# A change to a kernel

A Trainium2 kernel in raw Bass. Each change is traced through the code before it is run; then its result is given, and at the end why.

## The inputs

From the reference program:

~~~python
kernel_name = 'mk_xattn_ffn_d1_seqx_r8_26cd4e'
~~~

The reference program's inputs, by name, type and shape:

~~~text
x: float32 [8, 128, 128]
ctx_1024: float32 [8, 77, 128]
L0_xattn_wq: float32 [128, 128]
L0_xattn_wk: float32 [128, 128]
L0_xattn_wv: float32 [128, 128]
L0_xattn_wproj: float32 [128, 128]
L0_ffn_gate_w: float32 [32, 128]
L0_ffn_gate_bias: float32 [32]
L0_ffn_expert_gate: float32 [32, 64, 128]
L0_ffn_expert_up: float32 [32, 64, 128]
L0_ffn_expert_down: float32 [32, 128, 64]
L0_ffn_shared_gate: float32 [128, 128]
L0_ffn_shared_up: float32 [128, 128]
L0_ffn_shared_down: float32 [128, 128]
~~~

## The kernel

This version passes the check below.

~~~python
from contextlib import ExitStack
import concourse.bass as bass
from concourse import mybir
ALU = mybir.AluOpType
ACT = mybir.ActivationFunctionType
AX = mybir.AxisListType
F32 = mybir.dt.float32
I32 = mybir.dt.int32
BF16 = mybir.dt.bfloat16
F16 = mybir.dt.float16
P = 128
D = 128
B, S, SKV = 8, 128, 77
NH, HD = 16, 8
HALVES = 2
BH = B // HALVES * NH
TOK = B // HALVES * S
KV = B // HALVES * SKV
RR = S // NH
RL = TOK // P
C = D // HD
NKEY = SKV * C
CH = 4
CB = 2
CHUNKS = BH // (CH * CB)
NT = HALVES * CHUNKS
BUF = 3
NE = 32
NG = 4
TOPK = 8
PAIRS = NE // 2
UNITS = PAIRS + 1
ROUTED_SCALING = 2.5
EPS = 1e-5
XSCALE = 4096.0
WSCALE = 16384.0
SCALE = float(HD) ** -0.5
LN4096 = 8.317766166719343
PARTS = 3
ROWS = PARTS * PARTS * HD
VC = 3 * HD + 1
def block_kernel(nc, x, ctxT, wattn, gwT, gbias, eg, eu, ed, cf32, cbf16, cf16, csel, out):
    kd = nc.dram_tensor("kd", (HALVES, PARTS, HD, C, KV), BF16).ap()
    vd = nc.dram_tensor("vd", (B, HD, C, SKV), F32).ap()
    qd = nc.dram_tensor("qd", (HALVES, PARTS, HD, C, TOK), BF16).ap()
    od = nc.dram_tensor("od", (HALVES, C, RR, HD, BH), F32).ap()
    with ExitStack() as ctx:
        def sb(name, shape, dt=F32):
            return ctx.enter_context(nc.sbuf_tensor(name, shape, dt))
        def sem(name):
            return ctx.enter_context(nc.semaphore(name))
        x_sb = sb("x_sb", [P, HALVES, RL, D])
        ctx_sb = sb("ctx_sb", [P, HALVES, KV])
        wat = sb("wat", [P, 4, D])
        gw = sb("gw", [P, NE])
        gb = sb("gb", [P, NE])
        egu = sb("egu", [P, 2, UNITS, P])
        eds = sb("eds", [P, UNITS, P])
        VS = eds[0:B * HD].rearrange("p u m -> p (u m)")[:, 0:NKEY].rearrange("p (c n) -> p c n", c=C)
        cf = sb("cf", [P, P + NG * NG])
        cb = sb("cb", [P, P + CH * SKV], BF16)
        ch = sb("ch", [P, P], F16)
        sel = sb("sel", [3 * NE, PAIRS, P], BF16)
        identf = cf[:, 0:P]
        lower = cf[:, P:P + NG * NG]
        identb = cb[:, 0:P]
        maskneg = cb[:, P:P + CH * SKV]
        wall = sb("wall", [P, 2])
        wpow = sb("wpow", [P, 2])
        wfac = sb("wfac", [P, 2])
        winv = sb("winv", [P, 2])
        wh = sb("wh", [P, 2, UNITS * P], F16)
        wl = sb("wl", [P, 2, UNITS * P], F16)
        wmax = sb("wmax", [P, 2])
        wabs = wl[:, :, :].rearrange("p k n -> p (k n)").bitcast(F32)
        wsc = egu[:, :, :, :].rearrange("p k u m -> p k (u m)")
        stats = sb("stats", [P, HALVES * RL, 6])
        mv = sb("mv", [P, HALVES * RL, 2])
        lnv = sb("lnv", [P, HALVES * RL])
        lni = sb("lni", [P, HALVES * RL], I32)
        lny = sb("lny", [P, HALVES * RL])
        lnt = sb("lnt", [P, HALVES * RL])
        xn = sb("xn", [P, HALVES * RL, D])
        xn2 = xn[:, :, :].rearrange("p (f r) d -> p f r d", f=HALVES)
        y = xn2
        xnT = sb("xnT", [P, HALVES, TOK])
        xn2T = xnT
        xh = sb("xh", [P, HALVES, TOK], F16)
        xl = sb("xl", [P, HALVES, TOK], F16)
        QT = sb("QT", [P, HALVES, PARTS, TOK], BF16)
        KT = sb("KT", [P, HALVES, PARTS, KV], BF16)
        VT = sb("VT", [P, HALVES * KV])
        res = sb("res", [P, HALVES * KV])
        Sm = sb("Sm", [P, BUF, CB, CH, SKV])
        x1 = sb("x1", [P, HALVES, RL, D])
        CT = sb("CT", [P, HALVES, RR, BH])
        vres = CT.rearrange("p f r n -> p f (r n)")
        qres = x1[:, 1].rearrange("p l d -> p (l d)")
        QS = sb("QS", [ROWS, HALVES, C * RR, BH], BF16)
        KS = sb("KS", [P, HALVES, C, KV], BF16)
        P32 = KS[:, 0].rearrange("p c n -> p (c n)").bitcast(F32)[:, 0:BUF * CB * CH * SKV]\
            .rearrange("p (b g i j) -> p b g i j", b=BUF, g=CB, i=CH)
        KR = sb("KR", [ROWS, B, NKEY], BF16)
        VR = sb("VR", [B * HD, NKEY])
        VV = sb("VV", [SKV, B * NH, VC], BF16)
        mx = sb("mx", [P, BUF, CB * CH])
        Ph = sb("Ph", [P, BUF, CB, CH, SKV], F16)
        Pl = sb("Pl", [P, BUF, CB, CH, SKV], F16)
        PT = sb("PT", [SKV, 2, 2, CB * CH * P], F16)
        osum = sb("osum", [P, 2, CB * CH, HD])
        oden = sb("oden", [P, 2, CB * CH])
        On = QT[:, :].rearrange("p f a n -> p (f a n)").bitcast(F32)[:, 0:HALVES * HD * BH]\
            .rearrange("p (f e n) -> p f e n", f=HALVES, e=HD)
        bias12 = sb("bias12", [P, 1])
        wres = sb("wres", [P, RL, NE])
        gs = sb("gs", [P, RL, NE])
        ge = wres
        gsc = sb("gsc", [P, RL, NE])
        th = sb("th", [P, 6, RL * NG * 4])
        grp = sb("grp", [P, RL, NG])
        cmp = sb("cmp", [P, 2, RL, NG, NG])
        gcnt = sb("gcnt", [P, RL, NG])
        msk = sb("msk", [P, RL, NE])
        top8 = sb("top8", [P, RL, 8])
        repl = sb("repl", [P, RL, NE])
        wgt = sb("wgt", [P, RL, NE])
        wsum = sb("wsum", [P, RL])
        w3 = sb("w3", [P, RL, 3, NE], BF16)
        W3T = sb("W3T", [3 * NE, HALVES, TOK], BF16)
        flat = egu[:, :, :, :].rearrange("p k u m -> p (k u m)")
        sg, h1, hw = (flat[:, 2 * TOK * i:2 * TOK * (i + 1)].rearrange("p (b n) -> p b n", b=2) for i in range(3))
        ps = ctx.enter_context(nc.psum_tensor("ps", [P, 8, 512], F32))
        MISC = 7
        s_cf = sem("s_cf")
        s_x = [sem(f"s_x{i}") for i in range(HALVES)]
        s_ctx = sem("s_ctx")
        s_gw = sem("s_gw")
        s_eg = sem("s_eg")
        s_eu = sem("s_eu")
        k_high = sem("k_high")
        k_rest = sem("k_rest")
        k_middle = sem("k_middle")
        s_ed = sem("s_ed")
        s_cb = sem("s_cb")
        consts_set = sem("consts_set")
        k1_ordered = sem("k1_ordered")
        dve = sem("dve")
        wmax_ready = sem("wmax_ready")
        wall_ready = sem("wall_ready")
        wfac_ready = sem("wfac_ready")
        whigh_ready = sem("whigh_ready")
        wlow_ready = sem("wlow_ready")
        xn_ready = sem("xn_ready")
        xnT_psum = sem("xnT_psum")
        xnT_ready = sem("xnT_ready")
        k_psum = sem("k_psum")
        v_psum = sem("v_psum")
        q_psum = sem("q_psum")
        k_split = sem("k_split")
        v_copied = sem("v_copied")
        q_split = sem("q_split")
        k_dram = [sem(f"k_dram{i}") for i in range(HALVES)]
        v_dram = sem("v_dram")
        q_dram = sem("q_dram")
        o_dram = sem("o_dram")
        k_spread = [sem(f"k_spread{i}") for i in range(HALVES)]
        v_spread = sem("v_spread")
        q_spread = [sem(f"q_spread{i}") for i in range(HALVES)]
        c_spread = [sem(f"c_spread{i}") for i in range(HALVES)]
        k_ordered = sem("k_ordered")
        v_ordered = sem("v_ordered")
        vT_psum = sem("vT_psum")
        v_split = sem("v_split")
        v_rest = sem("v_rest")
        v_middle = sem("v_middle")
        scores_ready = sem("scores_ready")
        scores_used = sem("scores_used")
        exps_ready = sem("exps_ready")
        low_ready = sem("low_ready")
        pT_psum = sem("pT_psum")
        pT_high = sem("pT_high")
        pT_low = sem("pT_low")
        pv_ready = sem("pv_ready")
        o_ready = sem("o_ready")
        proj_psum = sem("proj_psum")
        xn2_ready = sem("xn2_ready")
        xn2T_psum = sem("xn2T_psum")
        xn2T_ready = sem("xn2T_ready")
        xlow_ready = sem("xlow_ready")
        logits_psum = sem("logits_psum")
        gscore_ready = sem("gscore_ready")
        w3_ready = sem("w3_ready")
        w3T_psum = sem("w3T_psum")
        w3T_ready = sem("w3T_ready")
        g_psum = sem("g_psum")
        u_psum = sem("u_psum")
        wb_psum = sem("wb_psum")
        silu_ready = sem("silu_ready")
        h_ready = sem("h_ready")
        down_done = sem("down_done")
        y_ready = sem("y_ready")
        s_out = sem("s_out")
        def token_view(t, hf, rh):
            v = t.rearrange("(f n) s d -> f (n s) d", f=HALVES)[hf]
            return v.rearrange("(a h l) d -> h a l d", h=2, l=RL)[rh]
        WN, W_EARLY, W0, WLOW0, LOW_ACT, KEYS_ACT = 8, 1, 2, 6, 6, (0, 1)
        PER_OP, PER_OP_END, PER_OP1 = 6, 3, 4
        POST = {0: dict(proj=10, turn=12, logits=13),
                1: dict(proj=2, turn=7, logits=9, w3=15)}
        block = ctx.enter_context(nc.Block())
        @block.sync
        def _(sp):
            def load_rows(hf):
                for rh in range(2):
                    sp.dma_start(x_sb[64 * rh:64 * rh + 64, hf], token_view(x, hf, rh)).then_inc(s_x[hf], 16)
            load_rows(0)
            sp.dma_start(ctx_sb[:, :, :], ctxT).then_inc(s_ctx, 16)
            sp.dma_start(wat[:, :, :], wattn).then_inc(s_ctx, 16)
            sp.dma_start(cf[:, :], cf32).then_inc(s_cf, 16)
            load_rows(1)
            sp.dma_start(egu[:, 0], eg).then_inc(s_eg, 16)
            sp.dma_start(egu[:, 1], eu).then_inc(s_eu, 16)
            sp.dma_start(cb[:, :], cbf16).then_inc(s_cb, 16)
            sp.dma_start(ch[:, :], cf16).then_inc(s_cb, 16)
            sp.wait_ge(k_split, 1)
            for hf in range(HALVES):
                sp.dma_start(kd[hf].rearrange("a e c n -> (e c) a n"), KT[:, hf]).then_inc(k_dram[hf], 16)
            sp.wait_ge(v_copied, 1)
            sp.dma_start(vd.rearrange("b e c n -> (e c) b n"), VT[:, :]).then_inc(v_dram, 16)
            def spread_keys(hf):
                sp.wait_ge(k_dram[hf], 16)
                for i in range(PARTS):
                    sp.dma_start(KS[PARTS * HD * i:PARTS * HD * (i + 1), hf].rearrange("p c n -> p (c n)"),
                                 kd[hf].rearrange("a e c n -> e a (c n)")).then_inc(k_spread[hf], 16)
            def store_queries(hf):
                sp.wait_ge(q_split, hf + 1)
                sp.dma_start(qd[hf].rearrange("a e c n -> (e c) a n"), QT[:, hf]).then_inc(q_dram, 16)
            def spread_queries(hf):
                sp.wait_ge(q_dram, 16 * (hf + 1))
                sp.dma_start(QS[:, hf].rearrange("p c n -> p (c n)"),
                             qd[hf].rearrange("a e c n -> (a e) (c n)").unsqueeze(1)
                             .broadcast_to([PARTS * HD, PARTS, C * TOK])).then_inc(q_spread[hf], 16)
            spread_keys(0)
            store_queries(0)
            sp.wait_ge(v_dram, 16)
            sp.dma_start(VS, vd.rearrange("b e c n -> (b e) c n")).then_inc(v_spread, 16)
            spread_keys(1)
            spread_queries(0)
            store_queries(1)
            spread_queries(1)
            sp.dma_start(gw[:, :], gwT).then_inc(s_gw, 16)
            sp.dma_start(gb[:, :], gbias.partition_broadcast(P)).then_inc(s_gw, 16)
            sp.dma_start(sel[:, :, :], csel).then_inc(s_gw, 16)
            sp.wait_ge(v_ordered, 1)
            sp.dma_start(eds[:, :, :], ed).then_inc(s_ed, 16)
            for hf in range(HALVES):
                sp.wait_ge(o_ready, CHUNKS * (hf + 1))
                sp.dma_start(od[hf].rearrange("c r e n -> (c r) e n"), On[:, hf]).then_inc(o_dram, 16)
                sp.wait_ge(o_dram, 16 * (hf + 1))
                sp.dma_start(CT[:, hf], od[hf].rearrange("c r e n -> e c r n")).then_inc(c_spread[hf], 16)
            for hf in range(HALVES):
                sp.wait_ge(y_ready, hf + 1)
                for rh in range(2):
                    sp.dma_start(token_view(out, hf, rh), y[64 * rh:64 * rh + 64, hf]).then_inc(s_out, 16)
            sp.wait_ge(s_out, 16 * 2 * HALVES)
        def value_part(bank, k):
            return VV[:, :].rearrange("p (b h) k -> p h b k", h=NH)[:, NH // 2 * bank:NH // 2 * (bank + 1), :, HD * k:HD * (k + 1)]
        def value_rest(bank):
            return vres[0:SKV, bank].rearrange("p (h b e) -> p h b e", h=NH // 2, b=B)
        def evacuate_low(t, engine, copy):
            engine.wait_ge(pT_psum, t + 1)
            if t >= 2:
                engine.wait_ge(pv_ready, t - 1)
            copy(PT[:, t % 2, 1, :].bitcast(F32), ps[0:SKV, 5, :]).then_inc(pT_low, 1)
        @block.gpsimd
        def _(pool):
            nc.gpsimd.memset(bias12[:, :], LN4096).then_inc(consts_set, 1)
            pool.wait_ge(consts_set, 1)
            nc.gpsimd.memset(VV[:, :, VC - 1:VC], 1.0).then_inc(consts_set, 1)
            pool.wait_ge(wmax_ready, 2)
            nc.gpsimd.partition_all_reduce(wall[:, :], wmax[:, :], P, bass.bass_isa.ReduceOp.max).then_inc(wall_ready, 1)
            pool.wait_ge(wall_ready, 1)
            for bank in range(2):
                pool.wait_ge(v_rest, bank + 1)
                nc.gpsimd.tensor_copy(value_part(bank, 1), value_rest(bank)).then_inc(v_middle, 1)
                pool.wait_ge(v_middle, bank + 1)
                nc.gpsimd.tensor_tensor(value_part(bank, 2), value_rest(bank), value_part(bank, 1), ALU.subtract)\
                    .then_inc(v_split, 1)
                pool.wait_ge(v_split, bank + 1)
            pool.wait_ge(k_spread[1], 16 * PARTS)
            for t in range(NT):
                pool.wait_ge(exps_ready, t + 1)
                if t:
                    pool.wait_ge(low_ready, t)
                if t >= BUF:
                    pool.wait_ge(pT_psum, t - BUF + 1)
                nc.gpsimd.tensor_tensor(Pl[:, t % BUF], P32[:, t % BUF], Ph[:, t % BUF], ALU.subtract)\
                    .then_inc(low_ready, 1)
                if t < 6:
                    b, a = 4 + t // 3, 26 * (t % 3)
                    e = min(a + 26, SKV)
                    pool.wait_ge(low_ready, t + 1)
                    nc.gpsimd.tensor_copy(KR[:, b, C * a:C * e].rearrange("p (r c) -> p r c", c=C),
                                          KS[0:ROWS, 1, :, SKV * (b - 4) + a:SKV * (b - 4) + e].rearrange("p c r -> p r c"))\
                        .then_inc(k1_ordered, 1)
                    pool.wait_ge(k1_ordered, t + 1)
                if WLOW0 <= t < WLOW0 + WN:
                    f = t - WLOW0
                    a, b = f * UNITS * P // WN, (f + 1) * UNITS * P // WN
                    pool.wait_ge(whigh_ready, f + 1)
                    pool.wait_ge(low_ready, t + 1)
                    nc.gpsimd.tensor_tensor(wl[:, :, a:b], wsc[:, :, a:b], wh[:, :, a:b], ALU.subtract)\
                        .then_inc(wlow_ready, 1)
                    pool.wait_ge(wlow_ready, f + 1)
        @block.scalar
        def _(act):
            def key_order(batches):
                for b in batches:
                    n = SKV * (b % 4)
                    i = nc.scalar.copy(KR[:, b].rearrange("p (r c) -> p r c", c=C),
                                       KS[0:ROWS, b // 4, :, n:n + SKV].rearrange("p c r -> p r c"))
                i.then_inc(k_ordered, 1)
            def exps(t):
                act.wait_ge(scores_used, t + 1)
                if t >= BUF:
                    act.wait_ge(pT_psum, t - BUF + 1)
                    act.wait_ge(low_ready, t - BUF + 1)
                b = t % BUF
                nc.scalar.activation(Ph[:, b], Sm[:, b], ACT.Exp, bias=bias12[:, 0:1], scale=SCALE)
                nc.scalar.activation(P32[:, b], Sm[:, b], ACT.Exp, bias=bias12[:, 0:1], scale=SCALE)\
                    .then_inc(exps_ready, 1)
            def weights_high(f):
                a, b = f * UNITS * P // WN, (f + 1) * UNITS * P // WN
                for k in range(2):
                    nc.scalar.activation(wh[:, k, a:b], wsc[:, k, a:b], ACT.Copy, scale=wfac[:, k:k + 1])
                    i = nc.scalar.activation(wsc[:, k, a:b], wsc[:, k, a:b], ACT.Copy, scale=wfac[:, k:k + 1])
                i.then_inc(whigh_ready, 1)
            def post(hf, at):
                step = POST[hf]
                if at == step["turn"]:
                    act.wait_ge(xn2T_psum, hf + 1)
                    nc.scalar.copy(xn2T[:, hf], ps[:, MISC, :])
                    nc.scalar.mul(xh[:, hf], ps[:, MISC, :], XSCALE).then_inc(xn2T_ready, 1)
                if at == step["logits"]:
                    act.wait_ge(logits_psum, hf + 1)
                    if hf:
                        act.wait_ge(w3_ready, hf)
                    logits = ps[:, MISC, 0:RL * NE].rearrange("p (r e) -> p r e", e=NE)
                    if hf:
                        nc.scalar.activation(gs[:, :, :], logits, ACT.Sigmoid).then_inc(gscore_ready, 1)
                    else:
                        nc.scalar.activation(ge[:, :, :], logits, ACT.Exp, scale=-1.0).then_inc(gscore_ready, 1)
                if at == step.get("w3", NT):
                    act.wait_ge(w3T_psum, hf + 1)
                    nc.scalar.copy(W3T[:, hf], ps[0:3 * NE, MISC, 0:TOK // 2].bitcast(BF16)).then_inc(w3T_ready, 1)
            act.wait_ge(k_psum, 1)
            nc.scalar.copy(KT[:, :, 0], ps[:, 2:4, 0:KV]).then_inc(k_high, 1)
            act.wait_ge(k_rest, 1)
            nc.scalar.copy(KT[:, :, 1], res[:, :].rearrange("p (f n) -> p f n", f=HALVES)).then_inc(k_middle, 1)
            def magnitudes(k, loaded):
                act.wait_ge(loaded, 16)
                if k:
                    act.wait_ge(wmax_ready, 1)
                nc.scalar.activation(wabs, wsc[:, k], ACT.Abs, accum_out=wmax[:, k:k + 1]).then_inc(wmax_ready, 1)
            def rows_turned(hf):
                act.wait_ge(xnT_psum, hf + 1)
                nc.scalar.copy(xnT[:, hf], ps[:, 3 * hf, :]).then_inc(xnT_ready, 1)
            rows_turned(0)
            act.wait_ge(v_psum, 1)
            nc.scalar.copy(VT[:, :].rearrange("p (f n) -> p f n", f=HALVES), ps[:, 4:6, 0:KV]).then_inc(v_copied, 1)
            magnitudes(0, s_eg)
            magnitudes(1, s_eu)
            act.wait_ge(v_spread, 16)
            nc.scalar.copy(VR[:, :].rearrange("p (r c) -> p r c", c=C), VS.rearrange("p c r -> p r c")).then_inc(v_ordered, 1)
            rows_turned(1)
            act.wait_ge(k_spread[0], 16 * PARTS)
            key_order([2, 3])
            act.wait_ge(wfac_ready, 1)
            for f in range(W_EARLY):
                weights_high(f)
            act.wait_ge(consts_set, 1)
            exps(0)
            for t in range(NT):
                if t + 1 < NT:
                    exps(t + 1)
                act.wait_ge(pT_psum, t + 1)
                if t >= 2:
                    act.wait_ge(pv_ready, t - 1)
                nc.scalar.copy(PT[:, t % 2, 0, :].bitcast(F32), ps[0:SKV, 4, :]).then_inc(pT_high, 1)
                if t >= LOW_ACT:
                    evacuate_low(t, act, nc.scalar.copy)
                if t in KEYS_ACT:
                    act.wait_ge(k_spread[1], 16 * PARTS)
                    key_order([6 + KEYS_ACT.index(t)])
                if 0 <= t - W0 < WN - W_EARLY:
                    weights_high(W_EARLY + t - W0)
                post(0, t)
            for hf in range(HALVES):
                for u in range(UNITS):
                    n = hf * UNITS + u
                    act.wait_ge(g_psum, n + 1)
                    if n >= 2:
                        act.wait_ge(h_ready, n - 1)
                    nc.scalar.activation(sg[:, n % 2], ps[:, n % 2, :], ACT.Silu, scale=winv[:, 0:1]).then_inc(silu_ready, 1)
                    if n == 1:
                        post(0, NT)
                    if hf == 0 and u:
                        post(1, u - 1)
        @block.vector
        def _(v):
            steps = [0]
            def link(ins):
                steps[0] += 1
                ins.then_inc(dve, 1)
                v.wait_ge(dve, steps[0])
            def after(ins):
                steps[0] += 1
                n = steps[0]
                ins.then_inc(dve, 1)
                yield
                v.wait_ge(dve, n)
            def row_stats(tiles):
                n = len(tiles)
                for r in range(n):
                    i = nc.vector.bn_stats(stats[:, r], tiles[r])
                    if r % 2:
                        yield from after(i)
                for r in range(n):
                    i = nc.vector.bn_aggr(mv[:, r], stats[:, r])
                yield from after(i)
                var, guess, y, t = lnv[:, 0:n], lni[:, 0:n], lny[:, 0:n], lnt[:, 0:n]
                yield from after(nc.vector.tensor_scalar(var, mv[:, 0:n, 1], EPS, None, ALU.add))
                yield from after(nc.vector.tensor_scalar(guess, var.bitcast(I32), 1, None, ALU.logical_shift_right))
                yield from after(nc.vector.tensor_scalar(y.bitcast(I32), guess, -1.0, 1597463007.0, ALU.mult, ALU.add))
                for _ in range(3):
                    yield from after(nc.vector.tensor_tensor(t, y, y, ALU.mult))
                    yield from after(nc.vector.scalar_tensor_tensor(out=t, in0=t, scalar=-0.5, in1=var, op0=ALU.mult, op1=ALU.mult))
                    yield from after(nc.vector.scalar_tensor_tensor(out=y, in0=t, scalar=1.5, in1=y, op0=ALU.add, op1=ALU.mult))
            def normalise_row(dst, src, r):
                return nc.vector.tensor_scalar(dst, src, mv[:, r, 0:1], lny[:, r:r + 1], ALU.subtract, ALU.mult)
            def split3(hi, mid, lo, src, tmp, done):
                yield from after(nc.vector.tensor_copy(hi, src))
                yield from after(nc.vector.tensor_tensor(tmp, src, hi, ALU.subtract))
                yield from after(nc.vector.tensor_copy(mid, tmp))
                nc.vector.tensor_tensor(lo, tmp, mid, ALU.subtract).then_inc(done, 1)
                yield
            def keys_split():
                rest = res[:, :].rearrange("p (f n) -> p f n", f=HALVES)
                v.wait_ge(k_high, 1)
                nc.vector.tensor_tensor(rest, ps[:, 2:4, 0:KV], KT[:, :, 0], ALU.subtract).then_inc(k_rest, 1)
                yield
                v.wait_ge(k_middle, 1)
                nc.vector.tensor_tensor(KT[:, :, 2], rest, KT[:, :, 1], ALU.subtract).then_inc(k_split, 1)
                yield
            def values_high(bank):
                v.wait_ge(vT_psum, 1)
                src = ps[0:SKV, 4 + bank, :].rearrange("p (h b e) -> p h b e", h=NH // 2, b=B)
                yield from after(nc.vector.tensor_copy(value_part(bank, 0), src))
                nc.vector.tensor_tensor(value_rest(bank), src, value_part(bank, 0), ALU.subtract).then_inc(v_rest, 1)
                yield
            def key_order(batches):
                for b in batches:
                    i = nc.vector.tensor_copy(KR[:, b].rearrange("p (r c) -> p r c", c=C),
                                              KS[0:ROWS, 0, :, SKV * b:SKV * (b + 1)].rearrange("p c r -> p r c"))
                i.then_inc(k_ordered, 1)
            def shift(t):
                v.wait_ge(scores_ready, t + 1)
                if t >= BUF:
                    v.wait_ge(exps_ready, t - BUF + 1)
                sc = ps[:, 2 * (t % 2):2 * (t % 2) + 2, 0:CH * SKV].rearrange("p g (i j) -> p g i j", j=SKV)
                m = mx[:, t % BUF].rearrange("p (g i) -> p g i", g=CB)
                link(nc.vector.tensor_reduce(m, sc, axis=AX.X, op=ALU.max))
                nc.vector.tensor_tensor(Sm[:, t % BUF], sc, m.unsqueeze(3).broadcast_to([P, CB, CH, SKV]),
                                        ALU.subtract).then_inc(scores_used, 1)
            def divide(t):
                hf, k = t // CHUNKS, t % CHUNKS
                v.wait_ge(pv_ready, t + 1)
                if t >= 2:
                    v.wait_ge(o_ready, t - 1)
                n = CB * CH
                o = ps[:, 6, 0:32 * n].rearrange("p (i k) -> p i k", k=32)
                s, d = osum[:, t % 2], oden[:, t % 2]
                nc.vector.reciprocal(d, o[:, :, VC - 1])
                link(nc.vector.tensor_reduce(s, o[:, :, 0:3 * HD].rearrange("p i (a e) -> p i e a", a=3), axis=AX.X, op=ALU.add))
                nc.vector.tensor_tensor(On[:, hf, :, n * k:n * (k + 1)].rearrange("p e i -> p i e"), s,
                                        d.unsqueeze(2).broadcast_to([P, n, HD]), ALU.mult).then_inc(o_ready, 1)
            def weight_factors():
                v.wait_ge(wall_ready, 1)
                link(nc.vector.tensor_scalar(wpow[:, :], wall[:, :], 2.0 ** -60, None, ALU.max))
                link(nc.vector.tensor_scalar(wpow[:, :].bitcast(I32), wpow[:, :].bitcast(I32), 0x7F800000, None,
                                             ALU.bitwise_and))
                nc.vector.tensor_scalar(winv[:, :], wpow[:, :], 1.0 / (WSCALE * XSCALE), None, ALU.mult)
                link(nc.vector.reciprocal(wfac[:, :], wpow[:, :]))
                nc.vector.tensor_scalar(wfac[:, :], wfac[:, :], WSCALE, None, ALU.mult).then_inc(wfac_ready, 1)
            def gate_scores(hf):
                v.wait_ge(gscore_ready, hf + 1)
                if hf == 0:
                    yield from after(nc.vector.tensor_scalar(ge[:, :, :], ge[:, :, :], 1.0, None, ALU.add))
                    yield from after(nc.vector.reciprocal(gs[:, :, :], ge[:, :, :]))
                yield from after(nc.vector.tensor_tensor(gsc[:, :, :], gs[:, :, :], gb[:, :].unsqueeze(1).broadcast_to([P, RL, NE]), ALU.add))
                hi = gsc[:, :, :].rearrange("p r (g k) -> p (r g) k", g=NG)
                lo = None
                n = NE // NG // 2
                k = 0
                while n >= 1:
                    a, b = hi[:, :, 0:n], hi[:, :, n:2 * n]
                    nh = th[:, 2 * (k % 2), 0:RL * NG * n].rearrange("p (q n) -> p q n", n=n)
                    nl = th[:, 2 * (k % 2) + 1, 0:RL * NG * n].rearrange("p (q n) -> p q n", n=n)
                    tl = th[:, 4, 0:RL * NG * n].rearrange("p (q n) -> p q n", n=n)
                    tm = th[:, 5, 0:RL * NG * n].rearrange("p (q n) -> p q n", n=n)
                    nc.vector.tensor_tensor(nh, a, b, ALU.max)
                    if lo is None:
                        yield from after(nc.vector.tensor_tensor(nl, a, b, ALU.min))
                    else:
                        nc.vector.tensor_tensor(tl, a, b, ALU.min)
                        yield from after(nc.vector.tensor_tensor(tm, lo[:, :, 0:n], lo[:, :, n:2 * n], ALU.max))
                        yield from after(nc.vector.tensor_tensor(nl, tl, tm, ALU.max))
                    hi, lo = nh, nl
                    n //= 2
                    k += 1
                g3 = grp[:, :, :]
                yield from after(nc.vector.tensor_tensor(g3, hi.rearrange("p (r g) n -> p r (g n)", r=RL),
                                             lo.rearrange("p (r g) n -> p r (g n)", r=RL), ALU.add))
            def gate_weights(hf):
                g3 = grp[:, :, :]
                other = g3.unsqueeze(2).broadcast_to([P, RL, NG, NG])
                own = g3.unsqueeze(3).broadcast_to([P, RL, NG, NG])
                nc.vector.tensor_tensor(cmp[:, 0], other, own, ALU.is_gt)
                yield from after(nc.vector.tensor_tensor(cmp[:, 1], other, own, ALU.is_equal))
                low4 = lower.rearrange("p (i j) -> p i j", i=NG).unsqueeze(1).broadcast_to([P, RL, NG, NG])
                yield from after(nc.vector.tensor_tensor(cmp[:, 1], cmp[:, 1], low4, ALU.mult))
                yield from after(nc.vector.tensor_reduce(gcnt[:, :, :].rearrange("p r g -> p (r g)"),
                                                         cmp[:, :].rearrange("p k r i j -> p (r i) k j"),
                                                         axis=AX.XY, op=ALU.add))
                yield from after(nc.vector.scalar_tensor_tensor(
                    out=msk[:, :, :].rearrange("p r (g k) -> p (r g) k", g=NG),
                    in0=gcnt[:, :, :].rearrange("p r g -> p (r g)").unsqueeze(2).broadcast_to([P, RL * NG, NE // NG]),
                    scalar=1.5, in1=gsc[:, :, :].rearrange("p r (g k) -> p (r g) k", g=NG), op0=ALU.is_lt, op1=ALU.mult))
                for r in range(RL):
                    i = nc.vector.max(top8[:, r], msk[:, r])
                yield from after(i)
                for r in range(RL):
                    i = nc.vector.match_replace(out=repl[:, r], in_to_replace=top8[:, r], in_values=msk[:, r], imm_value=-3.0e38)
                yield from after(i)
                yield from after(nc.vector.tensor_tensor(repl[:, :, :], repl[:, :, :], msk[:, :, :], ALU.not_equal))
                yield from after(nc.vector.tensor_tensor(wgt[:, :, :], gs[:, :, :], repl[:, :, :], ALU.mult))
                yield from after(nc.vector.tensor_reduce(wsum[:, :], wgt[:, :, :], axis=AX.X, op=ALU.add))
                yield from after(nc.vector.tensor_scalar(wsum[:, :], wsum[:, :], 1e-20, 1.0 / ROUTED_SCALING, ALU.add, ALU.mult))
                yield from after(nc.vector.reciprocal(wsum[:, :], wsum[:, :]))
                if hf:
                    v.wait_ge(w3T_psum, hf)
                factor = wsum[:, :].unsqueeze(2).broadcast_to([P, RL, NE])
                nc.vector.tensor_tensor(w3[:, :, 0], wgt[:, :, :], factor, ALU.mult)
                yield from after(nc.vector.tensor_tensor(wgt[:, :, :], wgt[:, :, :], factor, ALU.mult))
                yield from after(nc.vector.tensor_tensor(wres[:, :, :], wgt[:, :, :], w3[:, :, 0], ALU.subtract))
                yield from after(nc.vector.tensor_copy(w3[:, :, 1], wres[:, :, :]))
                nc.vector.tensor_tensor(w3[:, :, 2], wres[:, :, :], w3[:, :, 1], ALU.subtract).then_inc(w3_ready, 1)
            now = [0]
            def from_step(hf, name):
                while now[0] < POST[hf][name] + hf:
                    yield
            def post(hf):
                yield from from_step(hf, "proj")
                v.wait_ge(proj_psum, hf + 1)
                yield from after(nc.vector.tensor_tensor(x1[:, hf].rearrange("p l d -> p (l d)"),
                                                         x_sb[:, hf].rearrange("p l d -> p (l d)"), ps[:, MISC, :], ALU.add))
                yield from row_stats([x1[:, hf, r] for r in range(RL)])
                for r in range(RL):
                    i = normalise_row(xn2[:, hf, r], x1[:, hf, r], r)
                    if r < RL - 1:
                        yield
                i.then_inc(xn2_ready, 1)
                yield
                v.wait_ge(xn2_ready, hf + 1)
                yield from from_step(hf, "turn")
                v.wait_ge(xn2T_ready, hf + 1)
                nc.vector.scalar_tensor_tensor(out=xl[:, hf], in0=ps[:, MISC, :], scalar=XSCALE, in1=xh[:, hf],
                                               op0=ALU.mult, op1=ALU.subtract).then_inc(xlow_ready, 1)
                yield
                yield from from_step(hf, "logits")
                yield from gate_scores(hf)
                yield from gate_weights(hf)
            def all_of(stage):
                for _ in stage:
                    pass
            def some_of(stage, n):
                for _ in range(n):
                    next(stage, None)
            def beside(stage, other):
                for _ in stage:
                    next(other, None)
            def together(*stages):
                while stages:
                    stages = [s for s in stages if next(s, NT) != NT]
            def rows_norm(hf):
                v.wait_ge(s_x[hf], 32)
                if hf:
                    v.wait_ge(xn_ready, hf)
                yield from row_stats([x_sb[:, hf, r] for r in range(RL)])
                for r in range(RL):
                    i = normalise_row(xn[:, RL * hf + r], x_sb[:, hf, r], r)
                i.then_inc(xn_ready, 1)
                yield
            def queries_split(hf):
                v.wait_ge(q_psum, hf + 1)
                yield from split3(QT[:, hf, 0], QT[:, hf, 1], QT[:, hf, 2], ps[:, 6 + hf, :], qres[:, :], q_split)
            all_of(rows_norm(0))
            norm = rows_norm(1)
            beside(keys_split(), norm)
            beside(queries_split(0), norm)
            all_of(norm)
            weight_factors()
            v.wait_ge(k_spread[0], 16 * PARTS)
            key_order([0, 1])
            together(values_high(0), values_high(1))
            shift(0)
            shift(1)
            all_of(queries_split(1))
            stage = post(0)
            for t in range(NT):
                n = 0 if t <= POST[0]["proj"] else PER_OP if t < POST[0]["logits"] + 1 else PER_OP_END
                if t >= 2:
                    if t == 2:
                        v.wait_ge(q_dram, 32)
                    divide(t - 2)
                    some_of(stage, n)
                if t + 2 < NT:
                    shift(t + 2)
                    some_of(stage, n)
                if t < LOW_ACT:
                    evacuate_low(t, v, nc.vector.tensor_copy)
                now[0] = t
                some_of(stage, n)
            divide(NT - 2)
            some_of(stage, PER_OP_END)
            divide(NT - 1)
            now[0] = NT
            for hf in range(HALVES):
                for u in range(UNITS):
                    m = hf * UNITS + u
                    n = PER_OP1 if hf == 0 and u > POST[1]["proj"] else 0
                    if m == 1:
                        all_of(stage)
                        stage, now[0] = post(1), 0
                    v.wait_ge(silu_ready, m + 1)
                    v.wait_ge(u_psum, m + 1)
                    if m >= 2:
                        v.wait_ge(down_done, m - 1)
                    up_dst = h1 if u else hw
                    i = nc.vector.scalar_tensor_tensor(out=up_dst[:, m % 2], in0=ps[:, 2 + m % 2, :], scalar=winv[:, 1:2],
                                                       in1=sg[:, m % 2], op0=ALU.mult, op1=ALU.mult)
                    if u:
                        part = after(i)
                        next(part)
                        some_of(stage, min(n, 1))
                        next(part, None)
                        v.wait_ge(wb_psum, hf * PAIRS + u)
                        i = nc.vector.tensor_tensor(hw[:, m % 2], h1[:, m % 2], ps[:, 4 + m % 2, :], ALU.mult)
                    i.then_inc(h_ready, 1)
                    now[0] = u
                    some_of(stage, n)
                if hf == 0:
                    now[0] = NT
                    all_of(stage)
                v.wait_ge(down_done, UNITS * (hf + 1))
                nc.vector.tensor_tensor(y[:, hf].rearrange("p l d -> p (l d)"),
                                        x1[:, hf].rearrange("p l d -> p (l d)"), ps[:, 6, :], ALU.add).then_inc(y_ready, 1)
        @block.tensor
        def _(pe):
            mm = nc.tensor.matmul
            pe.wait_ge(s_ctx, 32)
            for hf in range(HALVES):
                i = mm(ps[:, 2 + hf, 0:KV], wat[:, 1], ctx_sb[:, hf], start=True, stop=True)
            i.then_inc(k_psum, 1)
            pe.wait_ge(s_cf, 16)
            def queries(hf):
                pe.wait_ge(xn_ready, hf + 1)
                if hf:
                    pe.wait_ge(k_split, 1)
                for r in range(RL):
                    i = nc.tensor.transpose(ps[:, 3 * hf, P * r:P * (r + 1)], xn[:, RL * hf + r], identf)
                i.then_inc(xnT_psum, 1)
                if hf == 0:
                    for f in range(HALVES):
                        i = mm(ps[:, 4 + f, 0:KV], wat[:, 2], ctx_sb[:, f], start=True, stop=True)
                    i.then_inc(v_psum, 1)
                pe.wait_ge(xnT_ready, hf + 1)
                mm(ps[:, 6 + hf, :], wat[:, 0], xnT[:, hf], start=True, stop=True).then_inc(q_psum, 1)
            def values():
                pe.wait_ge(v_ordered, 1)
                for h in range(NH):
                    i = nc.tensor.transpose(ps[0:SKV, 4 + h // 8, 64 * (h % 8):64 * (h % 8) + 64],
                                            VR[:, SKV * h:SKV * (h + 1)], identf[0:B * HD, 0:B * HD])
                i.then_inc(vT_psum, 1)
            def scores(t):
                hf, k = t // CHUNKS, t % CHUNKS
                if t >= 2:
                    pe.wait_ge(scores_used, t - 1)
                if k == 0:
                    pe.wait_ge(q_spread[hf], 16)
                    pe.wait_ge(k_ordered, 2 + 2 * hf)
                    if hf:
                        pe.wait_ge(k1_ordered, 6)
                for g in range(CB):
                    bank = 2 * (t % 2) + g
                    mm(ps[:, bank, 0:CH * SKV], identb, maskneg, start=True, stop=False)
                    for i in range(CH):
                        n = CH * (CB * k + g) + i
                        h = n % NH
                        last = mm(ps[:, bank, SKV * i:SKV * (i + 1)], QS[:, hf, :, n],
                                  KR[:, hf * (B // HALVES) + n // NH, SKV * h:SKV * (h + 1)], start=False, stop=(i == CH - 1))
                last.then_inc(scores_ready, 1)
            def turn(t):
                pe.wait_ge(low_ready, t + 1)
                if t == 0:
                    pe.wait_ge(v_rest, 2)
                if t >= 1:
                    pe.wait_ge(pT_high, t)
                    pe.wait_ge(pT_low, t)
                for part, src in ((0, Ph), (1, Pl)):
                    for q in range(CB * CH):
                        last = nc.tensor.transpose(ps[0:SKV, 4 + part, 64 * q:64 * (q + 1)].bitcast(F16),
                                                   src[:, t % BUF, q // CH, q % CH, :], ch[:, :])
                last.then_inc(pT_psum, 1)
            def weigh(t):
                hf, k = t // CHUNKS, t % CHUNKS
                pe.wait_ge(pT_high, t + 1)
                pe.wait_ge(pT_low, t + 1)
                if t == 0:
                    pe.wait_ge(v_split, 2)
                if t >= 1:
                    pe.wait_ge(o_ready, t)
                else:
                    pe.wait_ge(q_split, 1)
                for q in range(CB * CH):
                    for part in range(2):
                        last = mm(ps[:, 6, 32 * q:32 * q + VC], PT[:, t % 2, part, P * q:P * (q + 1)],
                                  VV[:, CB * CH * t + q, :], start=(part == 0), stop=(part == 1))
                last.then_inc(pv_ready, 1)
            def post(hf, at):
                step = POST[hf]
                if at == step["proj"]:
                    pe.wait_ge(c_spread[hf], 16)
                    for r in range(RL):
                        last = mm(ps[:, MISC, P * r:P * (r + 1)],
                                  CT[:, hf, 2 * r:2 * r + 2, :].rearrange("p r n -> p (r n)"), wat[:, 3],
                                  start=True, stop=True)
                    last.then_inc(proj_psum, 1)
                if at == step["turn"]:
                    pe.wait_ge(xn2_ready, hf + 1)
                    for r in range(RL):
                        last = nc.tensor.transpose(ps[:, MISC, P * r:P * (r + 1)], xn2[:, hf, r], identf)
                    last.then_inc(xn2T_psum, 1)
                if at == step["logits"]:
                    pe.wait_ge(s_gw, 48)
                    pe.wait_ge(xlow_ready, hf + 1)
                    for r in range(RL):
                        last = mm(ps[:, MISC, NE * r:NE * (r + 1)], xn2T[:, hf, P * r:P * (r + 1)], gw[:, :],
                                  start=True, stop=True)
                    last.then_inc(logits_psum, 1)
                if at == step.get("w3", NT):
                    pe.wait_ge(w3_ready, hf + 1)
                    for r in range(RL):
                        last = nc.tensor.transpose(ps[0:3 * NE, MISC, 64 * r:64 * (r + 1)].bitcast(BF16),
                                                   w3[:, r].rearrange("p a e -> p (a e)"), identb)
                    last.then_inc(w3T_psum, 1)
            queries(0)
            values()
            queries(1)
            pe.wait_ge(s_cb, 32)
            for t in range(2):
                scores(t)
            for t in range(NT):
                if t + 2 < NT:
                    scores(t + 2)
                turn(t)
                if t >= 1:
                    weigh(t - 1)
                post(0, t)
            pe.wait_ge(wlow_ready, WN)
            pe.wait_ge(scores_used, NT)
            def up(n):
                hf, u = n // UNITS, (n % UNITS - 1) % UNITS
                if u == PAIRS:
                    pe.wait_ge(xlow_ready, hf + 1)
                for k, ready in ((0, g_psum), (1, u_psum)):
                    if n >= 2:
                        pe.wait_ge(h_ready if k else silu_ready, n - 1)
                    w, wlo = wh[:, k, P * u:P * (u + 1)], wl[:, k, P * u:P * (u + 1)]
                    o = ps[:, 2 * k + n % 2, :]
                    mm(o, w, xh[:, hf], start=True, stop=False)
                    mm(o, w, xl[:, hf], start=False, stop=False)
                    mm(o, wlo, xh[:, hf], start=False, stop=True).then_inc(ready, 1)
            def routing(n):
                hf, u = n // UNITS, n % UNITS - 1
                if u == 0:
                    pe.wait_ge(w3T_ready, hf + 1)
                if n == 1:
                    pe.wait_ge(pT_high, NT)
                    pe.wait_ge(pT_low, NT)
                if u >= 0:
                    mm(ps[:, 4 + n % 2, :], sel[:, u], W3T[:, hf], start=True, stop=True).then_inc(wb_psum, 1)
            def down(n):
                hf, at = n // UNITS, n % UNITS
                u = (at - 1) % UNITS
                pe.wait_ge(h_ready, n + 1)
                if at == 0:
                    if hf:
                        pe.wait_ge(y_ready, hf)
                    else:
                        pe.wait_ge(o_ready, NT)
                for r in range(RL):
                    last = mm(ps[:, 6, P * r:P * (r + 1)], hw[:, n % 2, P * r:P * (r + 1)], eds[:, u],
                              start=(at == 0 and r == 0), stop=(at == UNITS - 1 and r == RL - 1))
                last.then_inc(down_done, 1)
                if hf == 0:
                    post(1, at)
            up(0)
            weigh(NT - 1)
            pe.wait_ge(s_ed, 16)
            for n in range(HALVES * UNITS):
                if n + 1 < HALVES * UNITS:
                    up(n + 1)
                    if n == 0:
                        post(0, NT)
                    routing(n + 1)
                down(n)
def kernel(x, ctx_1024, L0_xattn_wq, L0_xattn_wk, L0_xattn_wv, L0_xattn_wproj, L0_ffn_gate_w, L0_ffn_gate_bias,
           L0_ffn_expert_gate, L0_ffn_expert_up, L0_ffn_expert_down, L0_ffn_shared_gate, L0_ffn_shared_up,
           L0_ffn_shared_down):
    import numpy as np
    import ml_dtypes
    import concourse.bacc as bacc
    from concourse.bass_utils import run_bass_kernel_spmd
    def a(t):
        return np.ascontiguousarray(t)
    x = a(x)
    ctxT = a(np.asarray(ctx_1024).reshape(B * SKV, D).T).reshape(D, HALVES, KV)
    def lane_first(t):
        return t.reshape(D, C, HD).transpose(0, 2, 1).reshape(D, D)
    wattn = [lane_first(np.asarray(w).T) for w in (L0_xattn_wq, L0_xattn_wk, L0_xattn_wv)]
    wattn = a(np.stack(wattn + [lane_first(np.asarray(L0_xattn_wproj)).T], 1))
    gwT = a(np.asarray(L0_ffn_gate_w).T)
    def rows(e, s):
        t = np.concatenate([np.asarray(e).reshape(-1, D), np.asarray(s)], 0)
        return a(t.T.reshape(D, UNITS, P))
    eg = rows(L0_ffn_expert_gate, L0_ffn_shared_gate)
    eu = rows(L0_ffn_expert_up, L0_ffn_shared_up)
    dn = np.concatenate([np.asarray(L0_ffn_expert_down).transpose(0, 2, 1).reshape(-1, D),
                         np.asarray(L0_ffn_shared_down).T], 0)
    ed = a(dn.reshape(UNITS, P, D).transpose(1, 0, 2))
    p = np.arange(P)
    r = p % RR
    query = C * (RL * (r % 2) + r // 2) + p // RR
    neg = np.where(np.arange(SKV)[None, :] > query[:, None], -1e30, 0.0)
    cbf16 = np.concatenate([np.eye(P)] + [neg] * CH, 1).astype(ml_dtypes.bfloat16)
    low = np.tril(np.ones((NG, NG)), -1).reshape(1, -1).repeat(P, 0)
    cf32 = np.concatenate([np.eye(P), low], 1).astype(np.float32)
    cf16 = np.eye(P).astype(np.float16)
    expert = 2 * np.arange(PAIRS)[:, None] + np.arange(P)[None, :] // 64
    csel = np.tile(np.arange(NE)[:, None, None] == expert[None], (3, 1, 1)).astype(ml_dtypes.bfloat16)
    arrays = {"x": x, "ctxT": ctxT, "wattn": wattn, "gwT": gwT, "gbias": a(L0_ffn_gate_bias), "eg": eg, "eu": eu,
              "ed": ed, "cf32": cf32, "cbf16": cbf16, "cf16": cf16, "csel": csel}
    nc = bacc.Bacc("TRN2", target_bir_lowering=False, num_devices=1)
    aps = [nc.dram_tensor(k, t.shape, mybir.dt.from_np(t.dtype), kind="ExternalInput").ap() for k, t in arrays.items()]
    out = nc.dram_tensor("out", (B, S, D), F32, kind="ExternalOutput").ap()
    block_kernel(nc, *aps, out)
    r = run_bass_kernel_spmd(nc, [arrays], core_ids=[0])
    return r.results[0]["out"]
~~~

## The check

Each version is built for the chip and then run in the instruction-level simulator with its race detector on. The run must end, and the outputs must be finite and agree with the reference within bounds. A version can fail by a data race, a semaphore race, a deadlock, NaN or inf, wrong values, a read of memory that it has not written, or a refusal by the build. The simulator fills memory that was never written with NaN and refuses most reads of bytes that still belong to an earlier tile. The race detector takes semaphore waits and drains, with what follows from them, as order. Queue order serves between TensorE's matmuls and transposes, except in the row-tile case below; on another engine it does not order a compute instruction's write after an earlier compute instruction's read, whatever the distance. It also counts as data races, when nothing orders them, two engines on one PSUM bank and 32-partition quadrant, reads included; two matmuls from different row tiles of one tiling mode into one bank and quadrant; and two Pool instructions in which different Q7 cores both read or both write the same 16 partitions, the cores being counted from each operand's start partition. A wait on an engine's compute instruction covers its earlier compute instructions. Most reads of SBUF or PSUM bytes last written under another tensor's name are refused, padding included.

## Change 1, to the kernel above

~~~diff
--- before.py
+++ after.py
@@ -698,9 +698,11 @@
                     pe.wait_ge(scores_used, t - 1)
                 if k == 0:
                     pe.wait_ge(q_spread[hf], 16)
-                    pe.wait_ge(k_ordered, 2 + 2 * hf)
-                    if hf:
-                        pe.wait_ge(k1_ordered, 6)
+                    pe.wait_ge(k_ordered, 2)
+                if hf and k in (0, 2):
+                    pe.wait_ge(k1_ordered, 3 if k == 0 else 6)
+                if hf and k in (4, 6):
+                    pe.wait_ge(k_ordered, 3 if k == 4 else 4)
                 for g in range(CB):
                     bank = 2 * (t % 2) + g
                     mm(ps[:, bank, 0:CH * SKV], identb, maskneg, start=True, stop=False)
~~~

### Trace

1. The diff has one hunk, inside `scores(t)` on the TensorE queue.
 - `pe.wait_ge(k_ordered, 2 + 2 * hf)` at k == 0 becomes a constant 2.
 - The `k1_ordered` wait of 6 at hf 1, k == 0 becomes 3 at k == 0 and 6 at k == 2.
 - New `k_ordered` waits: 3 at k == 4 and 4 at k == 6, for hf 1 only.
 - The buffer guarded is KR, one batch index each. No operand, bank, shape or allocation changes.

2. Constants: BH = 4·16 = 64, CH·CB = 8, CHUNKS = 8, NT = 16. In `scores`, n = 4·(2k + g) + i runs over 8k..8k+7, and the batch is `hf * 4 + n // NH`, so the batch is 4·hf + k//2. For hf 1: k = 0,1 reads KR[:,4]; k = 2,3 reads 5; k = 4,5 reads 6; k = 6,7 reads 7. At k = 1, n = 8..15 and n//16 = 0; at k = 7, n = 56..63 gives 3, batch 7. The new waits sit exactly at the first trip of each batch.

3. Who writes batches 4 and 5? GpSimd, `if t < 6: b, a = 4 + t // 3, 26 * (t % 3)`. Trips 0, 1, 2 write KR[:,4] at key rows 0–26, 26–52, 52–77 (`min(78, 77)`); trips 3, 4, 5 write KR[:,5]. Each adds 1 to `k1_ordered`. Is 3 enough for batch 4? The pool itself does `pool.wait_ge(k1_ordered, t + 1)` after each, so increments 1, 2, 3 are strictly those of batch 4, all cores finished. The wait of 6 before scores(10) covers batch 5. This closes.

4. Who writes 6 and 7? ScalarE, `key_order([6 + KEYS_ACT.index(t)])` at t = 0 and t = 1. Contributions to `k_ordered`: VectorE `key_order([0, 1])`, ScalarE `key_order([2, 3])`, then ScalarE 6, then 7; four in all. Could value 3 be made of [2,3], 6 and 7 without VectorE's? ScalarE's trip 0 first passes `act.wait_ge(pT_psum, 1)`, which needs turn(0), which follows scores(0), which waited for `k_ordered` 2. Only [0,1] and [2,3] can make that 2. So the third increment is batch 6 and the fourth batch 7, ScalarE's queue being strict FIFO by the Trainium skill's PSUM page. Between them ScalarE also passes `act.wait_ge(pT_psum, 2)` for trip 1, though that wait does not name the semaphore of batch 6; both increments come from one engine in sequence.

5. Can a different increment meet the wait of 3 or 4, or the repeated wait of 2 at t = 8? By scores(8), issued in PE's loop trip 6, turn(5) has already waited `pT_high` ≥ 5. That increment is ScalarE's copy of trip 4, which follows both key copies of trips 0 and 1, and a wait on an engine's compute instruction covers its earlier compute instructions. All four `k_ordered` increments are therefore ordered before scores(8), and so the new thresholds 2, 3 and 4 see a settled 4. The semaphore is never cleared. This closes the semaphore question independently of step 4.

6. The same test for the pool: turn(5) waits `low_ready` ≥ 6, the Pl subtraction of trip 5, which follows trip 4's KR copy and its wait. Batch 4 is ordered before scores(8) twice over. Batch 5's last copy, trip 5, comes after that subtraction; it is needed only by scores(10), where the wait of 6 is printed.

7. Did the dropped early waits protect anything else? KS[:,1], the source, is written only by the spread of half 1; P32 aliases KS[:,0], 1848 fp32 = 3696 bf16 of 4928, so exps do not reach half 1. KR is not aliased and has no later writer. PE reading KR[:,4] while the pool may still write KR[:,5] touches disjoint bytes in each partition. The PSUM guard `pe.wait_ge(scores_used, t - 1)` is unchanged.

8. Deadlock? scores(8) needs pool trip 2; scores(10), in PE trip 8, needs pool trip 5, which needs exps(5) and low_ready 6, all upstream of turn(5), and its KR copy waits on nothing later. scores(12) and scores(14) need ScalarE trips 0 and 1. Every threshold is at or below the old one at that point and none exceeds its total (6 and 4).

9. Half 0: `if hf and ...` skips the new waits; k == 0 still waits for 2, covering batches 0–3. `q_spread[hf]` stays. First reads of KR remain of written bytes.

10. No fault found. The riskiest access is PE's read of KR[:,5] at scores(10) after the weakened early wait; `pe.wait_ge(k1_ordered, 3 if k == 0 else 6)` with k == 2 closes it. The version is expected to pass.

Verdict before the run: it passes the check (chance of passing: 95 in 100).

### Result

The version passed the check.

## Why change 1 passed

A near version deadlocked:

~~~text
DeadlockException: Deadlock detected!
simulate(): machine quiescent with 5 timeline(s) still parked — deadlock:
  Core 0: PE waits for ACT, ACT waits for PE.
  Core 0: PE is stuck at I-1655 (EventSemaphore, just before kernel.py:706): k_ordered (Sem141) is 2 and must be >= 4. ACT I-353 (TensorCopy, kernel.py:320) would add 1, but comes 11 instructions after I-338, where ACT is stuck; 1 more instruction would add to it.
  Core 0: ACT is stuck at I-338 (EventSemaphore, just before kernel.py:389): pT_psum (Sem151) is 6 and must be >= 7. PE I-1684 (Matmult, kernel.py:722) would add 1, but comes 27 instructions after I-1655, where PE is stuck; 9 more instructions would add to it.
[cut]
~~~

From that version to this one:

~~~diff
--- before.py
+++ after.py
@@ -204,5 +204,5 @@
             v = t.rearrange("(f n) s d -> f (n s) d", f=HALVES)[hf]
             return v.rearrange("(a h l) d -> h a l d", h=2, l=RL)[rh]
-        WN, W_EARLY, W0, WLOW0, LOW_ACT, KEYS_ACT = 8, 1, 0, 5, 8, (7, 8)
+        WN, W_EARLY, W0, WLOW0, LOW_ACT, KEYS_ACT = 8, 1, 2, 6, 6, (0, 1)
         PER_OP, PER_OP_END, PER_OP1 = 6, 3, 4
         POST = {0: dict(proj=10, turn=12, logits=13),
@@ -699,7 +699,9 @@
                 if k == 0:
                     pe.wait_ge(q_spread[hf], 16)
-                    pe.wait_ge(k_ordered, 2 + 2 * hf)
-                    if hf:
-                        pe.wait_ge(k1_ordered, 6)
+                    pe.wait_ge(k_ordered, 2)
+                if hf and k in (0, 2):
+                    pe.wait_ge(k1_ordered, 3 if k == 0 else 6)
+                if hf and k in (4, 6):
+                    pe.wait_ge(k_ordered, 3 if k == 4 else 4)
                 for g in range(CB):
                     bank = 2 * (t % 2) + g
~~~

Each read of half 1's keys still has its producer ahead of it. In `scores`, batch 4 + k // 2 is read, so KR[:,4], 5, 6 and 7 are first needed at t = 8, 10, 12 and 14. The waits there ask for `k1_ordered` 3 and 6, then `k_ordered` 3 and 4. The easiest break is a cycle, since ScalarE's key copies sit in the loop that waits for PE's `turn`.

The near version shows it. With `KEYS_ACT` (7, 8), ScalarE copies batches 6 and 7 in its trips 7 and 8, while `pe.wait_ge(k_ordered, 2 + 2 * hf)` asks for 4 at scores(8), which PE issues in trip 6 ahead of turn(6). PE stops with `k_ordered` at 2; ScalarE stops wanting `pT_psum` 7, which turn(6) would add. By its count that is likely the trip-6 wait `act.wait_ge(pT_psum, t + 1)`.

Here `KEYS_ACT` is (0, 1), so both copies need only turn(0) and turn(1); the old wait passed with that setting. The new waits would also break the cycle alone: scores(12) comes in PE trip 10, after turn(8). That combination is not run. The rule, from code and message: a wait must not precede, on its queue, an instruction its own increment depends on.

On a chip. No chip run of this version is shown, and a pass in the simulator leaves that open.

The trace in hindsight. The forecast was right. Step 8 decided it: the first need of batches 6 and 7 lies at scores(12) and scores(14), while their copies hang on ScalarE trips 0 and 1. Step 5 gives the order: turn(5) waits `pT_high` 5, from ScalarE's trip 4, after both key copies. Steps 2 and 3 recount correctly: batch 4 + k // 2, and three Pool copies for each of batches 4 and 5. The run settles the doubts about a race on KR and about a semaphore met by other increments, for the simulator only. No step rested on left-out lines.

To carry over. When a wait is split or moved in a software-pipelined loop, find the trip in which each increment is issued and check that it depends on nothing queued behind the wait; then check that each new threshold covers the batch first read there.
